# A change to a kernel

A Trainium2 kernel in Tile for eight cores. Each change is traced through the code before it is run; then its result is given, and at the end why.

## The inputs

From the reference program:

~~~python
kernel_name = 'mk_prb_d1_jaxref_r2_8f5741'
~~~

The reference program's inputs, by name, type and shape, before any split over the cores:

~~~text
L0_attn_x: bfloat16 [2, 4096, 512]
L0_attn_qkv_weight: bfloat16 [1536, 512]
L0_attn_proj_weight: bfloat16 [512, 512]
L0_attn_proj_bias: bfloat16 [512]
L0_ffn_enc_w: bfloat16 [512, 1024]
L0_ffn_enc_b: bfloat16 [1024]
L0_ffn_s2c_w: bfloat16 [1024, 64]
L0_ffn_s2c_b: bfloat16 [64]
L0_ffn_r_w1: bfloat16 [64, 64]
L0_ffn_r_b1: bfloat16 [64]
L0_ffn_r_w2: bfloat16 [64, 8]
L0_ffn_r_b2: bfloat16 [8]
L0_ffn_e_w1: bfloat16 [8, 64, 512]
L0_ffn_e_b1: bfloat16 [8, 512]
L0_ffn_e_w2: bfloat16 [8, 512, 64]
L0_ffn_e_b2: bfloat16 [8, 64]
L0_ffn_c2s_w: bfloat16 [64, 1024]
L0_ffn_c2s_b: bfloat16 [1024]
L0_ffn_dec_w: bfloat16 [1024, 512]
L0_ffn_dec_b: bfloat16 [512]
L0_ffn_ln_g: bfloat16 [512]
L0_ffn_ln_b: bfloat16 [512]
~~~

## The kernel

This version passes the check below.

~~~python
import concourse.bass as bass
from concourse import mybir
from concourse.replica_groups import get_cc_xor_peer_info
AF = mybir.ActivationFunctionType
ALU = mybir.AluOpType
AX = mybir.AxisListType
ET = mybir.EngineType
BF = mybir.dt.bfloat16
F32 = mybir.dt.float32
U32 = mybir.dt.uint32
P = 128
NT = 8
CH = 512
NCH = 2
TPC = CH // P
def input_shard_spec():
    return {"L0_attn_x": ("core_a", ("core_b", "hbm"), None)}
def kernel(tc, ins, outs):
    nc = tc.nc
    out = outs[0]
    x = ins["L0_attn_x"]
    groups = [list(range(8))]
    with tc.sbuf_pool(name="const", bufs=1) as cp, \
         tc.sbuf_pool(name="act", bufs=1) as ap, \
         tc.sbuf_pool(name="work", bufs=2) as wk, \
         tc.psum_pool(name="ps", bufs=1) as pp:
        NB = {"a": 5, "b": 3}
        def psum(tag, dtype=F32, n=512):
            return pp.tile([P, n], dtype, name="ps_" + tag, tag=tag, bufs=NB[tag])
        xt = x[:, :, :].rearrange("b (t p) c -> p (b t) c", p=P)
        x_sb = ap.tile([P, NT, 512], BF, name="x_sb")
        qkvw = ins["L0_attn_qkv_weight"][:, :].rearrange("(t p) c -> p t c", p=P)
        wn = wk.tile([P, 16, 512], BF, name="wn", tag="big", bufs=1)
        projw = ins["L0_attn_proj_weight"][:, :].rearrange("(t p) c -> p t c", p=P)
        enc_w = cp.tile([P, 4, 1024], BF, name="enc_w")
        dec_w = cp.tile([P, 8, 512], BF, name="dec_w")
        ew1 = cp.tile([P, 4, 512], BF, name="ew1")
        ew2 = cp.tile([P, 8, 4, 64], BF, name="ew2")
        s2cw = cp.tile([P, 8, 2, 64], BF, name="s2cw")
        c2sw = cp.tile([P, 1024], BF, name="c2sw")
        rw1 = cp.tile([P, P], BF, name="rw1")
        rw2 = cp.tile([P, 8], BF, name="rw2")
        brow = cp.tile([P, P], BF, name="brow")
        decb = cp.tile([P, 512], BF, name="decb")
        eb2 = cp.tile([P, 512], BF, name="eb2")
        g_bc = cp.tile([P, 512], BF, name="g_bc")
        pb_bc = cp.tile([P, 512], BF, name="pb_bc")
        lb_bc = cp.tile([P, 512], BF, name="lb_bc")
        nc.vector.memset(brow[:], 0.0)
        nc.vector.memset(rw1[:], 0.0)
        nc.vector.memset(rw2[:], 0.0)
        ident = cp.tile([P, P], BF, name="ident")
        nc.gpsimd.memset(ident[:], 1.0)
        nc.gpsimd.affine_select(out=ident[:], in_=ident[:], compare_op=ALU.is_equal, fill=0.0,
                                base=0, pattern=[[-1, P]], channel_multiplier=1)
        mhalf = cp.tile([P, 8], F32, name="mhalf")
        nc.gpsimd.memset(mhalf[:], -0.5)
        sy, sc, gp = nc.sync, nc.scalar, nc.gpsimd
        browe = cp.tile([P, P], BF, name="browe")
        encd = ins["L0_ffn_enc_w"][:, :].rearrange("(k p) h -> p k h", p=P)
        sy.dma_start(out=x_sb[:, 0:2, :], in_=xt[:, 0:2, :])
        sc.dma_start(out=x_sb[:, 2:4, :], in_=xt[:, 2:4, :])
        sy.dma_start(out=enc_w[:, :, 0:512], in_=encd[:, :, 0:512])
        sc.dma_start(out=enc_w[:, :, 512:1024], in_=encd[:, :, 512:1024])
        sy.dma_start(out=browe[0:8, :], in_=ins["L0_ffn_enc_b"][:].rearrange("(k p) -> k p", p=P))
        sy.dma_start(out=x_sb[:, 4:8, :], in_=xt[:, 4:8, :])
        sc.dma_start(out=wn[:, 4:8, :], in_=qkvw[:, 4:8, :])
        sc.dma_start(out=wn[:, 8:12, :], in_=qkvw[:, 8:12, :])
        warm = cp.tile([P, 1], F32, name="warm")
        nc.vector.memset(warm[:], 0.0)
        nc.scalar.activation(warm[:], warm[:], AF.Sigmoid)
        gp.dma_start(out=brow[0:32, :], in_=ins["L0_ffn_e_b1"][:, :].rearrange("e (k p) -> (e k) p", p=P))
        gp.dma_start(out=brow[40:48, :], in_=ins["L0_ffn_c2s_b"][:].rearrange("(k p) -> k p", p=P))
        s2cb = ins["L0_ffn_s2c_b"][:].unsqueeze(0)
        gp.dma_start(out=brow[48:49, 0:64], in_=s2cb)
        gp.dma_start(out=brow[48:49, 64:128], in_=s2cb)
        gp.dma_start(out=brow[49:50, 0:64], in_=ins["L0_ffn_r_b1"][:].unsqueeze(0))
        s2c_d = ins["L0_ffn_s2c_w"][:, :].rearrange("(k p) d -> p k d", p=P)
        sy.dma_start(out=s2cw[:, :, 0, :], in_=s2c_d)
        sy.dma_start(out=wn[:, 0:4, :], in_=qkvw[:, 0:4, :])
        sy.dma_start(out=wn[:, 12:16, :], in_=projw)
        sy.dma_start(out=rw1[0:64, 0:64], in_=ins["L0_ffn_r_w1"][:, :])
        sy.dma_start(out=rw2[0:64, :], in_=ins["L0_ffn_r_w2"][:, :])
        sy.dma_start(out=rw2[64:65, :], in_=ins["L0_ffn_r_b2"][:].unsqueeze(0))
        for a in range(2):
            sy.dma_start(out=ew1[a * 64:(a + 1) * 64, :, :],
                         in_=ins["L0_ffn_e_w1"][:, :, :].rearrange("(a b) d h -> b d a h", b=2)[a])
        sy.dma_start(out=ew2[:], in_=ins["L0_ffn_e_w2"][:, :, :].rearrange("e (k p) d -> p e k d", p=P))
        sy.dma_start(out=eb2[:], in_=ins["L0_ffn_e_b2"][:, :].flatten().partition_broadcast(P))
        sy.dma_start(out=c2sw[0:64, :], in_=ins["L0_ffn_c2s_w"][:, :])
        sy.dma_start(out=c2sw[64:128, :], in_=ins["L0_ffn_c2s_w"][:, :])
        sy.dma_start(out=dec_w[:], in_=ins["L0_ffn_dec_w"][:, :].rearrange("(k p) c -> p k c", p=P))
        sy.dma_start(out=decb[:], in_=ins["L0_ffn_dec_b"][:].partition_broadcast(P))
        sy.dma_start(out=pb_bc[:], in_=ins["L0_attn_proj_bias"][:].partition_broadcast(P))
        sy.dma_start(out=lb_bc[:], in_=ins["L0_ffn_ln_b"][:].partition_broadcast(P))
        sy.dma_start(out=g_bc[:], in_=ins["L0_ffn_ln_g"][:].partition_broadcast(P))
        def rstd_of(dst, var, n):
            nc.vector.tensor_scalar(out=dst, in0=var, scalar1=1e-5, scalar2=None, op0=ALU.add)
            return nc.gpsimd.tensor_tensor(out=dst, in0=dst, in1=mhalf[:, 0:n], op=ALU.pow)
        wT = cp.tile([P, 4, 2048], BF, name="wT")
        def wtrans(j, eng):
            for kt2 in range(2):
                ps = psum("b", BF, 1024)
                for a in range(2):
                    for o in range(4):
                        nc.tensor.transpose(ps[:, (a * 4 + o) * P:(a * 4 + o + 1) * P],
                                            wn[:, j * 4 + o, (kt2 * 2 + a) * P:(kt2 * 2 + a + 1) * P], ident[:])
                dst = wT[:, kt2 * 2:kt2 * 2 + 2, j * 512:(j + 1) * 512]
                src = ps[:].rearrange("p (a o) -> p a o", a=2)
                if eng == "v":
                    nc.vector.tensor_copy(dst, src)
                else:
                    nc.scalar.copy(dst, src)
        xnT = ap.tile([P, 4, NT * P], BF, name="xnT")
        mv = ap.tile([P, NT, 2], F32, name="mv")
        rstd = ap.tile([P, NT], F32, name="rstd")
        def ln_stats(t0):
            for t in (t0, t0 + 1):
                st = wk.tile([P, 6], F32, name="st")
                nc.vector.bn_stats(st[:], x_sb[:, t, :])
                nc.vector.bn_aggr(mv[:, t, :], st[:])
            return rstd_of(rstd[:, t0:t0 + 2], mv[:, t0:t0 + 2, 1], 2)
        def ln_norm(t, tag):
            xn = wk.tile([P, 512], BF, name="xn", bufs=2)
            nc.vector.tensor_scalar(out=xn[:], in0=x_sb[:, t, :], scalar1=mv[:, t, 0:1],
                                    scalar2=rstd[:, t:t + 1], op0=ALU.subtract, op1=ALU.mult)
            ps = psum(tag, BF, 512)
            for k in range(4):
                nc.tensor.transpose(ps[:, k * P:(k + 1) * P], xn[:, k * P:(k + 1) * P], ident[:])
            return ps
        def ln_copy(t, ps, eng):
            cpy = nc.scalar.copy if eng == "s" else nc.vector.tensor_copy
            cpy(xnT[:, :, t * P:(t + 1) * P], ps[:].rearrange("p (k n) -> p k n", k=4))
        def warm_pe(n):
            ps = psum("b")
            for _ in range(n):
                nc.tensor.matmul(ps[:, 0:P], lhsT=ident[:], rhs=ident[:], start=True, stop=True)
        k_sb = wk.tile([P, NT, 512], BF, name="k_sb", tag="r8")
        v_sb = wk.tile([P, NT, 4, 129], BF, name="v_sb", tag="r8")
        def kv(t):
            for which in range(2):
                ps = psum("b")
                for k in range(4):
                    nc.tensor.matmul(ps[:], lhsT=xnT[:, k, t * P:(t + 1) * P],
                                     rhs=wT[:, k, 512 * (which + 1):512 * (which + 2)],
                                     start=(k == 0), stop=(k == 3))
                if which == 0:
                    nc.scalar.activation(k_sb[:, t, :], ps[:], AF.Relu)
                else:
                    nc.vector.tensor_scalar_max(v_sb[:, t, :, 0:128], ps[:].rearrange("p (g n) -> p g n", g=4), 0.0)
        avg = cp.tile([P, P], BF, name="avg")
        mask = cp.tile([P, 8], F32, name="mask")
        iota = cp.tile([P, 8], F32, name="iota")
        def consts():
            nc.gpsimd.memset(avg[:], 1.0 / 128.0)
            nc.gpsimd.memset(mask[:], 1.0)
            nc.gpsimd.affine_select(out=mask[:], in_=mask[:], compare_op=ALU.is_ge, fill=0.0,
                                    base=0, pattern=[[-16, 8]], channel_multiplier=1)
            nc.gpsimd.affine_select(out=mask[:], in_=mask[:], compare_op=ALU.is_ge, fill=0.0,
                                    base=15, pattern=[[16, 8]], channel_multiplier=-1)
            for e in range(8):
                nc.gpsimd.memset(iota[:, e:e + 1], float(e))
            nc.gpsimd.memset(v_sb[:, :, :, 128:129], 1.0)
        bias = cp.tile([P, 64], F32, name="bias")
        biase = cp.tile([P, 8], F32, name="biase")
        with tc.manual_schedule(engines={ET.DVE, ET.PE, ET.Activation}):
            ln_stats(0)
            ln_stats(2)
            warm_pe(34)
            pss = [ln_norm(t, "a") for t in (0, 1)]
            ln_copy(0, pss[0], "s")
            pss += [ln_norm(t, "a") for t in (2, 3)]
            ln_copy(1, pss[1], "s")
            psb = psum("b", BF, 128)
            nc.tensor.transpose(psb[:, 0:8], browe[0:8, :], ident[0:8, 0:8])
            ln_copy(2, pss[2], "v")
            nc.vector.tensor_copy(biase[:], psb[:, 0:8])
            ln_copy(3, pss[3], "s")
            sp0 = wk.tile([P, 8, CH], BF, name="spk", tag="r8")
            pse = [psum("a") for _ in range(4)]
            for hf in range(2):
                for m in range(4):
                    for k in range(4):
                        nc.tensor.matmul(pse[m][:, hf * 256:(hf + 1) * 256], lhsT=enc_w[:, k, m * P:(m + 1) * P],
                                         rhs=xnT[:, k, hf * 256:(hf + 1) * 256], start=(k == 0), stop=(k == 3))
            for m in range(4):
                nc.scalar.activation(sp0[:, m, :], pse[m][:], AF.Sigmoid, bias=biase[:, m:m + 1])
            ln_stats(4)
            last_pow = ln_stats(6)
            for t in range(4, NT):
                ln_copy(t, ln_norm(t, "b"), "v")
        def bias_rest():
            psb = psum("b", BF, 128)
            nc.tensor.transpose(psb[:], brow[:], ident[:])
            nc.vector.tensor_copy(bias[:], psb[:, 0:64])
            nc.vector.memset(bias[64:65, 49:50], 1.0)
            nc.gpsimd.tensor_copy(s2cw[:, :, 1, :], s2cw[:, :, 0, :])
        vk_my = ap.tile([P, 4, 17], F32, name="vk_my")
        vk_all = ap.tile([P, 8, 68], F32, name="vk_all")
        out_all = ap.tile([P, NT, 7, 512], BF, name="out_all")
        def vk_partial():
            for g2 in range(2):
                ps = psum("b")
                for gi in range(2):
                    g = g2 * 2 + gi
                    for t in range(NT):
                        nc.tensor.matmul(ps[:, gi * 129:(gi + 1) * 129], lhsT=k_sb[:, t, g * P:(g + 1) * P],
                                         rhs=v_sb[:, t, g, :], start=(t == 0), stop=(t == NT - 1))
                for gi in range(2):
                    g = g2 * 2 + gi
                    tmp = wk.tile([P, 8, 16], F32, name="vktmp", bufs=1)
                    nc.vector.tensor_tensor(out=tmp[:], in0=ps[:, gi * 129:gi * 129 + 128].rearrange("p (h e) -> p h e", h=8),
                                            in1=mask[:].unsqueeze(2).to_broadcast([P, 8, 16]), op=ALU.mult)
                    nc.vector.tensor_reduce(out=vk_my[:, g, 0:16], in_=tmp[:].rearrange("p h e -> p e h"), axis=AX.X, op=ALU.add)
                    nc.vector.tensor_copy(vk_my[:, g, 16:17], ps[:, gi * 129 + 128:gi * 129 + 129])
        VKB = ap.tile([P, 4, 8, 16], BF, name="VKB")
        KSB = ap.tile([P, 4, 8], BF, name="KSB")
        def vk_sum():
            base = (nc.vector.partition_id() // 4) * 4
            vks = ap.tile([P, 4, 17], F32, name="vks")
            nc.vector.tensor_reduce(out=vks[:].rearrange("p a b -> p (a b)"),
                                    in_=vk_all[:, bass.ds(base, 4), :].rearrange("p r f -> p f r"),
                                    axis=AX.X, op=ALU.add)
            for g in range(4):
                nc.vector.tensor_tensor(out=VKB[:, g, :, :], in0=vks[:, g, 0:16].unsqueeze(1).to_broadcast([P, 8, 16]),
                                        in1=mask[:].unsqueeze(2).to_broadcast([P, 8, 16]), op=ALU.mult)
                nc.vector.tensor_scalar_mul(KSB[:, g, :], mask[:], vks[:, g, 16:17])
        qTs = {}
        def q_proj(c):
            qTs[c] = qT = wk.tile([P, 4, CH], BF, name="qT")
            for m in range(4):
                ps = psum("b")
                for k in range(4):
                    nc.tensor.matmul(ps[:], lhsT=wT[:, k, m * P:(m + 1) * P], rhs=xnT[:, k, c * CH:(c + 1) * CH],
                                     start=(k == 0), stop=(k == 3))
                nc.scalar.activation(qT[:, m, :], ps[:], AF.Relu)
        def enc(c, sp, ms):
            for m in ms:
                ps = psum("a")
                for k in range(4):
                    nc.tensor.matmul(ps[:], lhsT=enc_w[:, k, m * P:(m + 1) * P], rhs=xnT[:, k, c * CH:(c + 1) * CH],
                                     start=(k == 0), stop=(k == 3))
                nc.scalar.activation(sp[:, m, :], ps[:], AF.Sigmoid, bias=biase[:, m:m + 1])
            return sp
        def s2c(c, sp):
            ps = psum("a")
            for k in range(8):
                nc.tensor.matmul(ps[:], lhsT=s2cw[:, k, :, :], rhs=sp[:, k, :], start=(k == 0), stop=(k == 7))
            cont = wk.tile([P, CH], BF, name="cont", bufs=1)
            nc.vector.tensor_scalar_add(cont[:], ps[:], bias[:, 48:49])
            return cont
        def router(c, cont):
            ps = psum("a")
            nc.tensor.matmul(ps[:], lhsT=rw1[:], rhs=cont[:], start=True, stop=True)
            rh = wk.tile([P, CH], BF, name="rh", bufs=1)
            nc.vector.tensor_scalar(out=rh[:], in0=ps[:], scalar1=bias[:, 49:50], scalar2=0.0, op0=ALU.add, op1=ALU.max)
            lg = psum("a")
            for t in range(TPC):
                nc.tensor.matmul(lg[:, t * 8:(t + 1) * 8], lhsT=rh[:, t * P:(t + 1) * P], rhs=rw2[:], start=True, stop=True)
            lgs = wk.tile([P, TPC, 8], F32, name="lgs")
            nc.vector.tensor_copy(lgs[:].rearrange("p t e -> p (t e)"), lg[:, 0:TPC * 8])
            mx = wk.tile([P, TPC, 8], F32, name="mx")
            ix = wk.tile([P, TPC, 8], U32, name="ix")
            for t in range(TPC):
                nc.vector.max(mx[:, t, :], lgs[:, t, :])
                nc.vector.max_index(ix[:, t, :], mx[:, t, :], lgs[:, t, :])
            ixf = wk.tile([P, TPC, 2], F32, name="ixf")
            nc.vector.tensor_copy(ixf[:], ix[:, :, 0:2])
            w = wk.tile([P, TPC, 2], F32, name="wts")
            nc.vector.tensor_tensor(out=w[:, :, 0], in0=mx[:, :, 0], in1=mx[:, :, 1], op=ALU.subtract)
            nc.vector.tensor_tensor(out=w[:, :, 1], in0=mx[:, :, 1], in1=mx[:, :, 0], op=ALU.subtract)
            nc.scalar.activation(w[:], w[:], AF.Sigmoid)
            comb = wk.tile([P, TPC, 8], F32, name="comb")
            c2 = wk.tile([P, TPC, 8], F32, name="c2")
            iob = iota[:].unsqueeze(1).to_broadcast([P, TPC, 8])
            for j, dst in ((0, comb), (1, c2)):
                nc.vector.tensor_tensor(out=dst[:], in0=iob, in1=ixf[:, :, j:j + 1].to_broadcast([P, TPC, 8]), op=ALU.is_equal)
                nc.vector.tensor_tensor(out=dst[:], in0=dst[:], in1=w[:, :, j:j + 1].to_broadcast([P, TPC, 8]), op=ALU.mult)
            nc.vector.tensor_tensor(out=comb[:], in0=comb[:], in1=c2[:], op=ALU.add)
            return comb
        flip = [0]
        def e1(c, cont):
            eh = wk.tile([P, 8, 4, CH], BF, name="eh", tag="big", bufs=1)
            for a in range(4):
                for h in range(4):
                    pss = [psum("a"), psum("a")]
                    for b in range(2):
                        nc.tensor.matmul(pss[b][:], lhsT=ew1[b * 64:(b + 1) * 64, a, h * P:(h + 1) * P],
                                         rhs=cont[b * 64:(b + 1) * 64, :], start=True, stop=True)
                    for b in range(2):
                        e = a * 2 + b
                        bcol = bias[:, e * 4 + h:e * 4 + h + 1]
                        flip[0] += 1
                        if flip[0] % 8 in (0, 2, 4, 5, 7):
                            nc.scalar.activation(eh[:, e, h, :], pss[b][:], AF.Relu, bias=bcol)
                        else:
                            nc.vector.tensor_scalar(out=eh[:, e, h, :], in0=pss[b][:], scalar1=bcol, scalar2=0.0,
                                                    op0=ALU.add, op1=ALU.max)
            return eh
        def e2(c, eh, comb):
            mps = psum("a")
            for t in range(TPC):
                ps = psum("a")
                nc.tensor.matmul(ps[:], lhsT=avg[:], rhs=eb2[:], start=True, stop=False)
                for e in range(8):
                    for h in range(4):
                        nc.tensor.matmul(ps[:, e * 64:(e + 1) * 64], lhsT=eh[:, e, h, t * P:(t + 1) * P],
                                         rhs=ew2[:, e, h, :], start=False, stop=(e == 7 and h == 3))
                prod = wk.tile([P, 8, 64], BF, name="prod")
                nc.vector.tensor_tensor(out=prod[:], in0=ps[:].rearrange("p (e d) -> p e d", e=8),
                                        in1=comb[:, t, :].unsqueeze(2).to_broadcast([P, 8, 64]), op=ALU.mult)
                for j in range(4):
                    nc.tensor.matmul(mps[:, t * P:(t + 1) * P], lhsT=prod[:, 2 * j:2 * j + 2, :], rhs=ident[:],
                                     start=(j == 0), stop=(j == 3))
            moe = wk.tile([P, CH], BF, name="moe", bufs=1)
            nc.vector.tensor_copy(moe[:], mps[:])
            return moe
        def c2s(c, moe):
            rt = wk.tile([P, 8, CH], BF, name="rates", tag="r8")
            for m in range(8):
                ps = psum("a")
                nc.tensor.matmul(ps[:], lhsT=c2sw[:, m * P:(m + 1) * P], rhs=moe[:], start=True, stop=True)
                nc.scalar.activation(rt[:, m, :], ps[:], AF.Sigmoid, bias=bias[:, 40 + m:41 + m])
            return rt
        def attn_den(c):
            den = psum("b")
            for tl in range(TPC):
                for g in range(4):
                    nc.tensor.matmul(den[:, tl * 32 + g * 8:tl * 32 + (g + 1) * 8], lhsT=qTs[c][:, g, tl * P:(tl + 1) * P],
                                     rhs=KSB[:, g, :], start=True, stop=True)
            rec = wk.tile([P, TPC, 32], F32, name="rec")
            rf = rec[:].rearrange("p t h -> p (t h)")
            nc.vector.tensor_scalar_add(rf, den[:, 0:TPC * 32], 1e-15)
            nc.vector.reciprocal(rf, rf)
            return rec
        def attn(t, rec):
            tl = t % TPC
            num = psum("b")
            for g in range(4):
                nc.tensor.matmul(num[:, g * P:(g + 1) * P], lhsT=qTs[t // TPC][:, g, tl * P:(tl + 1) * P],
                                 rhs=VKB[:, g, :, :], start=True, stop=True)
            pi = wk.tile([P, 32, 16], BF, name="pi")
            nc.vector.tensor_tensor(out=pi[:], in0=num[:].rearrange("p (h e) -> p h e", h=32),
                                    in1=rec[:, tl, :].unsqueeze(2).to_broadcast([P, 32, 16]), op=ALU.mult)
            ps = psum("b", BF, 512)
            pif = pi[:].rearrange("p h e -> p (h e)")
            for k in range(4):
                nc.tensor.transpose(ps[:, k * P:(k + 1) * P], pif[:, k * P:(k + 1) * P], ident[:])
            piT = wk.tile([P, 512], BF, name="piT", bufs=4)
            nc.scalar.copy(piT[:], ps[:])
            return piT
        def proj(t, piT):
            y = psum("b")
            for k in range(4):
                nc.tensor.matmul(y[:], lhsT=piT[:, k * P:(k + 1) * P], rhs=wT[:, k, 1536:2048], start=(k == 0), stop=(k == 3))
            nc.vector.tensor_tensor(out=x_sb[:, t, :], in0=y[:], in1=x_sb[:, t, :], op=ALU.add)
        def dec(t, rt):
            tl = t % TPC
            ps = psum("b" if t < TPC else "a")
            nc.tensor.matmul(ps[:], lhsT=avg[:], rhs=decb[:], start=True, stop=False)
            for k in range(8):
                nc.tensor.matmul(ps[:], lhsT=rt[:, k, tl * P:(tl + 1) * P], rhs=dec_w[:, k, :], start=False, stop=(k == 7))
            d = wk.tile([P, 512], BF, name="dec")
            nc.scalar.activation(d[:], ps[:], AF.Sigmoid)
            st = wk.tile([P, 6], F32, name="st2")
            mv2 = wk.tile([P, 2], F32, name="mv2")
            rs2 = wk.tile([P, 1], F32, name="rs2")
            nc.vector.bn_stats(st[:], d[:])
            nc.vector.bn_aggr(mv2[:], st[:])
            rstd_of(rs2[:], mv2[:, 1:2], 1)
            if t < NT - 2:
                nb = wk.tile([P, 1], F32, name="nb")
                nc.vector.scalar_tensor_tensor(out=nb[:], in0=mv2[:, 0:1], scalar=-1.0, in1=rs2[:], op0=ALU.mult, op1=ALU.mult)
                nc.scalar.activation(d[:], d[:], AF.Identity, bias=nb[:], scale=rs2[:])
                nc.vector.tensor_tensor(out=d[:], in0=d[:], in1=g_bc[:], op=ALU.mult)
                nc.gpsimd.tensor_tensor(out=x_sb[:, t, :], in0=x_sb[:, t, :], in1=d[:], op=ALU.add)
            else:
                nc.vector.scalar_tensor_tensor(out=d[:], in0=d[:], scalar=mv2[:, 0:1], in1=g_bc[:],
                                               op0=ALU.subtract, op1=ALU.mult)
                nc.vector.scalar_tensor_tensor(out=x_sb[:, t, :], in0=d[:], scalar=rs2[:], in1=x_sb[:, t, :],
                                               op0=ALU.mult, op1=ALU.add)
        with tc.collective(replica_groups=groups, shared_outs=[vk_all[:], out_all[:]], sems=9) as cc:
            def exchange():
                inc = cc.remote_dma_broadcast_einops(vk_all[:], vk_my[:].rearrange("p a b -> p (a b)"),
                                                     remote_sem=cc.sems[8], repeat="R p f -> S p R f")
                cc.wait_inc(cc.sems[8], inc, acquire=[vk_all[:]])
            flat = out[:, :, :].rearrange("b (r t p) c -> t p (b r) c", r=4, p=P)
            def send_to_0(t):
                for arm in tc.SwitchCoreId([mybir.EngineType.Pool, mybir.EngineType.SP], n=128):
                    r = arm.logical % 8
                    if r:
                        peer = get_cc_xor_peer_info(arm.logical, r)
                        cc.remote_dma(out_all[:, t, r - 1, :], x_sb[:, t, :], remote_sem=cc.sems[t], pid=peer.peer_pid,
                                      routing_id=peer.peer_routing_id, dma_engine_mask=peer.peer_dma_mask)
                    else:
                        total = sum(get_cc_xor_peer_info(arm.logical + q, q).peer_dma_mask.bit_count() for q in range(1, 8))
                        cc.wait_inc(cc.sems[t], total, acquire=[out_all[:, t, :, :]])
                        nc.sync.dma_start(out=flat[t][:, 0, :], in_=x_sb[:, t, :])
                        nc.sync.dma_start(out=flat[t][:, 1:8, :], in_=out_all[:, t, :, :])
            with tc.issue_after(last_pow.ins):
                consts()
            enc(0, sp0, range(4, 8))
            bias_rest()
            wtrans(1, "s")
            wtrans(2, "v")
            wtrans(0, "s")
            wtrans(3, "v")
            cont = s2c(0, sp0)
            comb = router(0, cont)
            eh = e1(0, cont)
            for t in range(NT):
                kv(t)
            vk_partial()
            exchange()
            with tc.issue_after(cc.last_trigger.ins):
                nc.gpsimd.tensor_tensor(out=pb_bc[:], in0=pb_bc[:], in1=lb_bc[:], op=ALU.add)
                for t in range(NT):
                    nc.gpsimd.tensor_tensor(out=x_sb[:, t, :], in0=x_sb[:, t, :], in1=pb_bc[:], op=ALU.add)
            moe = e2(0, eh, comb)
            rt = c2s(0, moe)
            q_proj(0)
            vk_sum()
            sp1 = wk.tile([P, 8, CH], BF, name="spk", tag="r8")
            enc(1, sp1, range(8))
            cont = s2c(1, sp1)
            comb = router(1, cont)
            eh = e1(1, cont)
            rec = attn_den(0)
            for t in range(4):
                piT = attn(t, rec)
                dec(t, rt)
                proj(t, piT)
                send_to_0(t)
            q_proj(1)
            rec = attn_den(1)
            moe = e2(1, eh, comb)
            rt = c2s(1, moe)
            piT = [attn(t, rec) for t in range(4, NT)]
            dec(4, rt)
            proj(4, piT[0])
            send_to_0(4)
            dec(5, rt)
            proj(5, piT[1])
            send_to_0(5)
            dec(6, rt)
            dec(7, rt)
            proj(6, piT[2])
            send_to_0(6)
            proj(7, piT[3])
            send_to_0(7)
~~~

## The check

Each version is built for the chip and then run in the instruction-level simulator with its race detector on. The run must end, and the outputs must be finite and agree with the reference within bounds. A version can fail by a data race, a semaphore race, a deadlock, NaN or inf, wrong values, a read of memory that it has not written, or a refusal by the build. The simulator fills memory that was never written with NaN and refuses most reads of bytes that still belong to an earlier tile. Tile gives a tile its slot at its first write; tiles of one tag take their slots in the order in which the code first writes them, while other ready work may be reordered; a deadlock over slots is found when the kernel is built.

## Change 1, to the kernel above

~~~diff
--- before.py
+++ after.py
@@ -226,14 +226,15 @@
                                         in1=mask[:].unsqueeze(2).to_broadcast([P, 8, 16]), op=ALU.mult)
                 nc.vector.tensor_scalar_mul(KSB[:, g, :], mask[:], vks[:, g, 16:17])
         qTs = {}
-        def q_proj(c):
-            qTs[c] = qT = wk.tile([P, 4, CH], BF, name="qT")
-            for m in range(4):
+        def q_proj(c, ms=range(4)):
+            if c not in qTs:
+                qTs[c] = wk.tile([P, 4, CH], BF, name="qT")
+            for m in ms:
                 ps = psum("b")
                 for k in range(4):
                     nc.tensor.matmul(ps[:], lhsT=wT[:, k, m * P:(m + 1) * P], rhs=xnT[:, k, c * CH:(c + 1) * CH],
                                      start=(k == 0), stop=(k == 3))
-                nc.scalar.activation(qT[:, m, :], ps[:], AF.Relu)
+                nc.scalar.activation(qTs[c][:, m, :], ps[:], AF.Relu)
         def enc(c, sp, ms):
             for m in ms:
                 ps = psum("a")
@@ -254,6 +255,8 @@
             nc.tensor.matmul(ps[:], lhsT=rw1[:], rhs=cont[:], start=True, stop=True)
             rh = wk.tile([P, CH], BF, name="rh", bufs=1)
             nc.vector.tensor_scalar(out=rh[:], in0=ps[:], scalar1=bias[:, 49:50], scalar2=0.0, op0=ALU.add, op1=ALU.max)
+            return rh
+        def router2(c, rh):
             lg = psum("a")
             for t in range(TPC):
                 nc.tensor.matmul(lg[:, t * 8:(t + 1) * 8], lhsT=rh[:, t * P:(t + 1) * P], rhs=rw2[:], start=True, stop=True)
@@ -281,47 +284,54 @@
         flip = [0]
         def e1(c, cont):
             eh = wk.tile([P, 8, 4, CH], BF, name="eh", tag="big", bufs=1)
-            for a in range(4):
-                for h in range(4):
-                    pss = [psum("a"), psum("a")]
+            def burst(i):
+                a, hp = i // 2, i % 2
+                pss = [[psum("a"), psum("a")] for _ in range(2)]
+                for j in range(2):
+                    h = hp * 2 + j
                     for b in range(2):
-                        nc.tensor.matmul(pss[b][:], lhsT=ew1[b * 64:(b + 1) * 64, a, h * P:(h + 1) * P],
+                        nc.tensor.matmul(pss[j][b][:], lhsT=ew1[b * 64:(b + 1) * 64, a, h * P:(h + 1) * P],
                                          rhs=cont[b * 64:(b + 1) * 64, :], start=True, stop=True)
+                for j in range(2):
+                    h = hp * 2 + j
                     for b in range(2):
                         e = a * 2 + b
                         bcol = bias[:, e * 4 + h:e * 4 + h + 1]
                         flip[0] += 1
                         if flip[0] % 8 in (0, 2, 4, 5, 7):
-                            nc.scalar.activation(eh[:, e, h, :], pss[b][:], AF.Relu, bias=bcol)
+                            nc.scalar.activation(eh[:, e, h, :], pss[j][b][:], AF.Relu, bias=bcol)
                         else:
-                            nc.vector.tensor_scalar(out=eh[:, e, h, :], in0=pss[b][:], scalar1=bcol, scalar2=0.0,
+                            nc.vector.tensor_scalar(out=eh[:, e, h, :], in0=pss[j][b][:], scalar1=bcol, scalar2=0.0,
                                                     op0=ALU.add, op1=ALU.max)
-            return eh
+            return eh, [lambda i=i: burst(i) for i in range(8)]
         def e2(c, eh, comb):
             mps = psum("a")
-            for t in range(TPC):
+            moe = wk.tile([P, CH], BF, name="moe", bufs=1)
+            prods = {}
+            def main(t):
                 ps = psum("a")
                 nc.tensor.matmul(ps[:], lhsT=avg[:], rhs=eb2[:], start=True, stop=False)
                 for e in range(8):
                     for h in range(4):
                         nc.tensor.matmul(ps[:, e * 64:(e + 1) * 64], lhsT=eh[:, e, h, t * P:(t + 1) * P],
                                          rhs=ew2[:, e, h, :], start=False, stop=(e == 7 and h == 3))
-                prod = wk.tile([P, 8, 64], BF, name="prod")
+                prods[t] = prod = wk.tile([P, 8, 64], BF, name="prod")
                 nc.vector.tensor_tensor(out=prod[:], in0=ps[:].rearrange("p (e d) -> p e d", e=8),
                                         in1=comb[:, t, :].unsqueeze(2).to_broadcast([P, 8, 64]), op=ALU.mult)
+            def fold(t):
                 for j in range(4):
-                    nc.tensor.matmul(mps[:, t * P:(t + 1) * P], lhsT=prod[:, 2 * j:2 * j + 2, :], rhs=ident[:],
+                    nc.tensor.matmul(mps[:, t * P:(t + 1) * P], lhsT=prods[t][:, 2 * j:2 * j + 2, :], rhs=ident[:],
                                      start=(j == 0), stop=(j == 3))
-            moe = wk.tile([P, CH], BF, name="moe", bufs=1)
-            nc.vector.tensor_copy(moe[:], mps[:])
-            return moe
+                if t == TPC - 1:
+                    nc.vector.tensor_copy(moe[:], mps[:])
+            return moe, main, fold
         def c2s(c, moe):
             rt = wk.tile([P, 8, CH], BF, name="rates", tag="r8")
-            for m in range(8):
+            def part(m):
                 ps = psum("a")
                 nc.tensor.matmul(ps[:], lhsT=c2sw[:, m * P:(m + 1) * P], rhs=moe[:], start=True, stop=True)
                 nc.scalar.activation(rt[:, m, :], ps[:], AF.Sigmoid, bias=bias[:, 40 + m:41 + m])
-            return rt
+            return rt, part
         def attn_den(c):
             den = psum("b")
             for tl in range(TPC):
@@ -333,7 +343,7 @@
             nc.vector.tensor_scalar_add(rf, den[:, 0:TPC * 32], 1e-15)
             nc.vector.reciprocal(rf, rf)
             return rec
-        def attn(t, rec):
+        def attn1(t, rec):
             tl = t % TPC
             num = psum("b")
             for g in range(4):
@@ -342,6 +352,8 @@
             pi = wk.tile([P, 32, 16], BF, name="pi")
             nc.vector.tensor_tensor(out=pi[:], in0=num[:].rearrange("p (h e) -> p h e", h=32),
                                     in1=rec[:, tl, :].unsqueeze(2).to_broadcast([P, 32, 16]), op=ALU.mult)
+            return pi
+        def attn2(pi):
             ps = psum("b", BF, 512)
             pif = pi[:].rearrange("p h e -> p (h e)")
             for k in range(4):
@@ -373,13 +385,19 @@
                 nc.vector.scalar_tensor_tensor(out=nb[:], in0=mv2[:, 0:1], scalar=-1.0, in1=rs2[:], op0=ALU.mult, op1=ALU.mult)
                 nc.scalar.activation(d[:], d[:], AF.Identity, bias=nb[:], scale=rs2[:])
                 nc.vector.tensor_tensor(out=d[:], in0=d[:], in1=g_bc[:], op=ALU.mult)
-                nc.gpsimd.tensor_tensor(out=x_sb[:, t, :], in0=x_sb[:, t, :], in1=d[:], op=ALU.add)
+                eng = nc.gpsimd if t < TPC else nc.vector
+                eng.tensor_tensor(out=x_sb[:, t, :], in0=x_sb[:, t, :], in1=d[:], op=ALU.add)
             else:
                 nc.vector.scalar_tensor_tensor(out=d[:], in0=d[:], scalar=mv2[:, 0:1], in1=g_bc[:],
                                                op0=ALU.subtract, op1=ALU.mult)
                 nc.vector.scalar_tensor_tensor(out=x_sb[:, t, :], in0=d[:], scalar=rs2[:], in1=x_sb[:, t, :],
                                                op0=ALU.mult, op1=ALU.add)
         with tc.collective(replica_groups=groups, shared_outs=[vk_all[:], out_all[:]], sems=9) as cc:
+            def pool_bias():
+                with tc.issue_after(cc.last_trigger.ins):
+                    nc.gpsimd.tensor_tensor(out=pb_bc[:], in0=pb_bc[:], in1=lb_bc[:], op=ALU.add)
+                    for t in range(NT):
+                        nc.gpsimd.tensor_tensor(out=x_sb[:, t, :], in0=x_sb[:, t, :], in1=pb_bc[:], op=ALU.add)
             def exchange():
                 inc = cc.remote_dma_broadcast_einops(vk_all[:], vk_my[:].rearrange("p a b -> p (a b)"),
                                                      remote_sem=cc.sems[8], repeat="R p f -> S p R f")
@@ -399,52 +417,87 @@
                         nc.sync.dma_start(out=flat[t][:, 1:8, :], in_=out_all[:, t, :, :])
             with tc.issue_after(last_pow.ins):
                 consts()
-            enc(0, sp0, range(4, 8))
-            bias_rest()
-            wtrans(1, "s")
-            wtrans(2, "v")
-            wtrans(0, "s")
-            wtrans(3, "v")
-            cont = s2c(0, sp0)
-            comb = router(0, cont)
-            eh = e1(0, cont)
-            for t in range(NT):
-                kv(t)
-            vk_partial()
-            exchange()
-            with tc.issue_after(cc.last_trigger.ins):
-                nc.gpsimd.tensor_tensor(out=pb_bc[:], in0=pb_bc[:], in1=lb_bc[:], op=ALU.add)
-                for t in range(NT):
-                    nc.gpsimd.tensor_tensor(out=x_sb[:, t, :], in0=x_sb[:, t, :], in1=pb_bc[:], op=ALU.add)
-            moe = e2(0, eh, comb)
-            rt = c2s(0, moe)
-            q_proj(0)
-            vk_sum()
-            sp1 = wk.tile([P, 8, CH], BF, name="spk", tag="r8")
-            enc(1, sp1, range(8))
-            cont = s2c(1, sp1)
-            comb = router(1, cont)
-            eh = e1(1, cont)
-            rec = attn_den(0)
-            for t in range(4):
-                piT = attn(t, rec)
-                dec(t, rt)
-                proj(t, piT)
-                send_to_0(t)
-            q_proj(1)
-            rec = attn_den(1)
-            moe = e2(1, eh, comb)
-            rt = c2s(1, moe)
-            piT = [attn(t, rec) for t in range(4, NT)]
-            dec(4, rt)
-            proj(4, piT[0])
-            send_to_0(4)
-            dec(5, rt)
-            proj(5, piT[1])
-            send_to_0(5)
-            dec(6, rt)
-            dec(7, rt)
-            proj(6, piT[2])
-            send_to_0(6)
-            proj(7, piT[3])
-            send_to_0(7)
+            with tc.manual_schedule(engines={ET.PE}):
+                enc(0, sp0, range(4, 8))
+                wtrans(1, "s")
+                wtrans(2, "v")
+                cont = s2c(0, sp0)
+                bias_rest()
+                wtrans(0, "s")
+                wtrans(3, "v")
+                kv(0)
+                rh = router(0, cont)
+                kv(1)
+                comb = router2(0, rh)
+                eh, bursts = e1(0, cont)
+                for i in range(8):
+                    bursts[i]()
+                    if i + 2 < NT:
+                        kv(i + 2)
+                    if i == 6:
+                        vk_partial()
+                exchange()
+                pool_bias()
+                moe, main, fold = e2(0, eh, comb)
+                for t in range(TPC):
+                    main(t)
+                    if t:
+                        fold(t - 1)
+                q_proj(0, (0,))
+                fold(3)
+                q_proj(0, (1,))
+                rt, part = c2s(0, moe)
+                for m in range(8):
+                    part(m)
+                    if m % 4 == 3:
+                        q_proj(0, (2 + m // 4,))
+                sp1 = wk.tile([P, 8, CH], BF, name="spk", tag="r8")
+                vk_sum()
+                enc(1, sp1, range(8))
+                rec = attn_den(0)
+                cont = s2c(1, sp1)
+                pi = [attn1(0, rec)]
+                dec(0, rt)
+                rh = router(1, cont)
+                piT = [attn2(pi[0])]
+                pi.append(attn1(1, rec))
+                dec(1, rt)
+                comb = router2(1, rh)
+                piT.append(attn2(pi[1]))
+                eh, bursts = e1(1, cont)
+                for i in range(8):
+                    bursts[i]()
+                    if i < 2:
+                        proj(i, piT[i])
+                        send_to_0(i)
+                        pi.append(attn1(i + 2, rec))
+                        q_proj(1, (i,))
+                    elif i < 4:
+                        piT.append(attn2(pi[i]))
+                        dec(i, rt)
+                    elif i < 6:
+                        proj(i - 2, piT[i - 2])
+                        send_to_0(i - 2)
+                        q_proj(1, (i - 2,))
+                rec = attn_den(1)
+                moe, main, fold = e2(1, eh, comb)
+                pi, piT = {}, {}
+                for t in range(TPC):
+                    pi[t] = attn1(4 + t, rec)
+                    main(t)
+                    if t:
+                        fold(t - 1)
+                    piT[t] = attn2(pi[t])
+                proj(4, piT[0])
+                fold(3)
+                proj(5, piT[1])
+                rt, part = c2s(1, moe)
+                for m in range(8):
+                    part(m)
+                    if m == 3:
+                        proj(6, piT[2])
+                for t in range(4):
+                    dec(4 + t, rt)
+                    if t == 0:
+                        proj(7, piT[3])
+                    send_to_0(4 + t)
~~~

### Trace

1. The diff, hunk by hunk:
   - `q_proj(c, ms)`: creates `qTs[c]` once, writes columns `m in ms`; tag "qT" (2 slots), PSUM tag "b".
   - `router` is split into `router` (returns `rh`) and `router2` (`lg`, top-2, `comb`).
   - `e1` returns `eh` and eight `burst` closures, each with four PSUM "a" tiles.
   - `e2` returns `moe`, `main`, `fold`; `prod` is kept in `prods`; `mps` and `moe` are written by `fold`.
   - `c2s` returns `rt` and `part(m)`.
   - `attn` is split into `attn1` (`num`, `pi`) and `attn2` (transposes, `piT`).
   - `dec`: for t = 4, 5 the final add moves from Pool to DVE.
   - `pool_bias` wraps the former block.
   - Main sequence: rewritten under `tc.manual_schedule(engines={ET.PE})`, so PE keeps the code's order. Moved, among others: `bias_rest`, `kv`, `vk_partial`, `q_proj`, `attn1`, `attn2`, `proj`, `dec`, `send_to_0`.

2. `q_proj` coverage. For c = 0 the calls give m = 0, m = 1, then at part m = 3 `2 + 3 // 4` = 2, and at m = 7 `2 + 7 // 4` = 3. For c = 1: i = 0 gives 0, i = 1 gives 1, i = 4 gives 2, i = 5 gives 3. All four columns are written before `attn_den(0)` and `attn_den(1)`. Two qT tiles fit two slots.

3. `e1` bursts. i = 0: a = 0, hp = 0, h = 0, 1. i = 3: a = 1, hp = 1, h = 2, 3. i = 7: a = 3, hp = 1, h = 2, 3. With b in {0, 1} this covers 32 (e, h) pairs. A burst takes 4 of 5 "a" banks. Can it hold PE for ever? Each tile's reader is an ACT or DVE operation that needs only matmuls already issued, so banks come back.

4. `e2`. PE order is main(0), main(1), fold(0), main(2), fold(1), main(3), fold(2), fold(3). `prod` has 2 slots: prod 2 needs prod 0 released by fold(0), which is earlier on PE; prod 3 needs fold(1), also earlier. `mps` takes its bank at its first write in fold(0) and gives it back after the `moe` copy in fold(3). `mps` is written in four column groups of one bank, each with its own start. A later start clears bits of the bank, but earlier groups are complete by then, and the Trainium skill's PSUM page says only bits are cleared, not data. Numbers survive.

5. Tag "r8", 2 slots. First writes in code order: `sp0` (manual block), `v_sb` (memset in `consts`), `k_sb` (kv(0)), rates 0, `sp1`, rates 1. `k_sb` needs `sp0` released, whose last reader is `s2c(0, sp0)`, placed before `kv(0)`. Rates 0 and `sp1` need `k_sb` and `v_sb` released by `vk_partial`, at i = 6. Rates 1 needs one slot of rates 0 (dec(3)) or `sp1` (s2c(1)), both earlier. No cycle appears.

6. `kv` coverage: 0 and 1 before the bursts, then i = 0..5 give 2..7; `vk_partial` follows at i = 6. All eight token tiles are written before it reads them. Tag "big": `wn` ends with `wtrans(3, "v")`, before burst 0; the second `eh` follows all of e2(0).

7. Attention. `pi` has 2 slots: attn1(2) at i = 0 needs attn2(pi[0]), which is earlier; attn1(3) at i = 1 needs attn2(pi[1]), earlier. `piT` has 4 slots; proj(0..3) are all traced by i = 5, before the second set. `send_to_0(t)` comes after both `dec(t)` and `proj(t)` for t = 0..3. For t = 4..7: proj(4), (5), (6) are before the last loop, proj(7) is in its trip 0, and each send follows its dec. The two residual additions commute apart from rounding.

8. The moved `bias_rest()`. Old order: `enc(0, sp0, range(4, 8))`, `bias_rest()`, transposes, `cont = s2c(0, sp0)`. New order: `enc`, `wtrans(1, "s")`, `wtrans(2, "v")`, `cont = s2c(0, sp0)`, `bias_rest()`. Question: what does s2c read that only `bias_rest` writes?
   - `s2c` runs `nc.tensor.matmul(ps[:], lhsT=s2cw[:, k, :, :], ...)`, 2 × 64 = 128 stationary columns. The DMA writes only `s2cw[:, :, 0, :]`. The other 64 columns come from `nc.gpsimd.tensor_copy(s2cw[:, :, 1, :], s2cw[:, :, 0, :])` inside `bias_rest`.
   - `s2c` then runs `nc.vector.tensor_scalar_add(cont[:], ps[:], bias[:, 48:49])`. The writers of `bias` are `nc.vector.tensor_copy(bias[:], psb[:, 0:64])` and `nc.vector.memset(bias[64:65, 49:50], 1.0)`, both in `bias_rest`.

9. Could some other line write these bytes earlier? `biase` is a separate tile, written from `browe` in the first block; it serves only the encoder. The memsets cover `brow`, `rw1`, `rw2` and `ident`, not `bias` or `s2cw`. Nothing else names them.

10. Could scheduling repair it? Dependencies are recorded from tile accesses in code order. A read traced before the write gets a write-after-read edge: `bias_rest`'s Pool copy into `s2cw[:, :, 1, :]` must wait until the s2c matmuls have read it. So the order makes the stale read certain. `bias` is worse: a tile gets its slot at first write, and at this read it has had none.

11. The consequence in numbers: for k = 0 the matmul loads stationary columns 64..127 from bytes no instruction has written, NaN in the simulator, filling `ps` partitions 64..127 with NaN. Then `cont` adds a never-written column on all 128 partitions. Everything computed from this `cont` would be spoiled, but the unwritten read comes first.

12. Remaining places. `router(0, cont)` reads `bias[:, 49:50]` after `bias_rest`, so it is ordered. For c = 1, s2c reads both operands after they are written. The DVE add in `dec` for t = 4, 5 takes bf16 SBUF operands starting at partition 0, legal on that engine. The order of `sems[t]` sends is still t = 0..7, with the same waits. The body of `manual_schedule` and its handling of `SwitchCoreId` are left out.

13. Weighing: slot, bank and semaphore checks close. The certain fault is `cont = s2c(0, sp0)` traced before `bias_rest()`, which reads half of `s2cw` and all of `bias[:, 48:49]` unwritten. NaN in the outputs would be its later effect, and a build complaint about the tile without a slot is a lesser possibility. The forecast is a failure by a read of memory never written.

Verdict before the run: it reads memory that it has not written, or goes out of bounds (chance of passing: 2 in 100).

### Result

The version read memory that it had not written, or went out of bounds.

~~~text
concourse.bass_interp.WorkerFailure: Worker process crashed during simulation: 1 (exit code 1), 2 (exit code 1), 3 (exit code 1), 4 (exit code 1), 5 (exit code 1), 6 (exit code 1), 7 (exit code 1), 8 (exit code 1)
Worker 1 raised RuntimeError: Attempt to read data for sbuf tensor s2cw_112 (id: 12) accessed memory that's partially uninitialized
(The other workers' errors are in this exception's `raised`, and on stderr.)
~~~

## Trying a fix

Step 8 found this fault: the message's `s2cw_112` is the tile `s2cw`, partially uninitialized at the first `s2c`. The call `bias_rest()` must be traced before `cont = s2c(0, sp0)`; placing it after `wtrans(2, "v")` keeps the two transposes ahead of it.

~~~diff
--- before.py
+++ after.py
@@ -422,6 +422,6 @@
                 wtrans(1, "s")
                 wtrans(2, "v")
+                bias_rest()
                 cont = s2c(0, sp0)
-                bias_rest()
                 wtrans(0, "s")
                 wtrans(3, "v")
~~~

With the swap, the Pool copy fills `s2cw[:, :, 1, :]` and the DVE copy fills `bias` before `s2c` reads either, so both unwritten reads close. The `brow` transpose takes one of three "b" banks and its copy to `bias` needs nothing later on PE, so no slot cycle arises. The remaining risk is a second fault in the rewritten sequence, such as the sends' switch inside `manual_schedule`; the counts and coverage recounted from the code hold, so a pass is likely. Chance of passing: 89 in 100.

The patched version passed the check.

The pass confirms that, in the simulator, both reads now find written bytes and the rewritten sequence raises no second fault; the patched version was not run on a chip. The patch cures the fault and gives up only starting `s2c` ahead of the `brow` transpose. Placing `bias_rest()` before `wtrans(1, "s")`, as before the change, would also serve. "the two transposes" are two `wtrans` calls of sixteen transposes each.

## Why change 1 failed

The deciding rule comes from the code and the message: Tile takes its dependencies from accesses in traced order, so a read traced before its bytes' only writer gets unwritten data. Before the change, calling `bias_rest()` ahead of `s2c` protected these lines. A chip would be harmed: by the code, whatever those bytes held would enter `cont` partitions 64 to 127, and a stale bias all 128 (not run).

The trace in hindsight. The forecast was right, and for the right cause. Step 8 decided it, with step 10 showing that scheduling cannot mend the order. Step 9's list of memsets, "The memsets cover `brow`, `rw1`, `rw2` and `ident`", is incomplete: `mhalf`, `warm`, `avg`, `mask`, `iota` and the last column of `v_sb` are memset too, as is `bias[64:65, 49:50]` inside `bias_rest`; none of them writes the missing bytes before `s2c`. Step 12 leaves the body of `manual_schedule` open as unprinted. Step 13's doubt that the build might object first is settled: the simulator ran and stopped on the read. The pass of the patched version settles the slot and bank checks of steps 2 to 7 and, in the simulator, the semaphore check of step 12.

To carry over. When calls to helpers are reordered in Tile, list every tile slice each helper writes as well as what its name suggests, and check that each reader that needs what the helper writes there is still traced after it; here `bias_rest` also filled half of `s2cw`.
